# A change to a kernel

A Trainium2 kernel in Tile for eight cores. Each change is traced through the code before it is run; then its result is given, and at the end why.

## The inputs

From the reference program:

~~~python
kernel_name = 'mk_seq_preln_d1_jaxref_r8_4b14d4'
_drawn_inputs = setup_float32
def setup_float32(seed: int=0):
    np.random.seed(seed)
    _w = jnp.asarray
    def _L0_attn_setup():
        import jax, jax.numpy as jnp
        import numpy as np
        HEADS = 16
        def _fm(t):
            return jax.nn.elu(t) + 1.0
        key = jax.random.key(0)
        ks = jax.random.split(key, 9)
        B, N, D = (4, 1024, 128)
        s = 1.0 / np.sqrt(D)
        return {'x': jax.random.normal(ks[0], (B, N, D), dtype=jnp.float32), 'wq': jax.random.normal(ks[1], (D, D), dtype=jnp.float32) * s, 'bq': jnp.zeros((D,), dtype=jnp.float32), 'wk': jax.random.normal(ks[2], (D, D), dtype=jnp.float32) * s, 'bk': jnp.zeros((D,), dtype=jnp.float32), 'wv': jax.random.normal(ks[3], (D, D), dtype=jnp.float32) * s, 'bv': jnp.zeros((D,), dtype=jnp.float32), 'wo': jax.random.normal(ks[4], (D, D), dtype=jnp.float32) * s, 'bo': jnp.zeros((D,), dtype=jnp.float32)}
    _L0_attn_in = _L0_attn_setup()
    def _L0_ffn_setup():
        import jax, jax.numpy as jnp
        import numpy as np
        B, S, D, E, F = (2, 256, 128, 8, 512)
        key = jax.random.key(0)
        ks = jax.random.split(key, 4)
        return {'hidden_states': jax.random.normal(ks[0], (B, S, D), dtype=jnp.float32), 'Wr': jax.random.normal(ks[1], (D, E), dtype=jnp.float32) * (1.0 / np.sqrt(D)), 'W1': jax.random.normal(ks[2], (E, D, F), dtype=jnp.float32) * (1.0 / np.sqrt(D)), 'b1': jnp.zeros((E, F), dtype=jnp.float32), 'W2': jax.random.normal(ks[3], (E, F, D), dtype=jnp.float32) * (1.0 / np.sqrt(F)), 'b2': jnp.zeros((E, D), dtype=jnp.float32)}
    _L0_ffn_in = _L0_ffn_setup()
    _d = {'L0_attn_x': _L0_attn_in['x'], 'L0_attn_wq': _L0_attn_in['wq'], 'L0_attn_bq': _L0_attn_in['bq'], 'L0_attn_wk': _L0_attn_in['wk'], 'L0_attn_bk': _L0_attn_in['bk'], 'L0_attn_wv': _L0_attn_in['wv'], 'L0_attn_bv': _L0_attn_in['bv'], 'L0_attn_wo': _L0_attn_in['wo'], 'L0_attn_bo': _L0_attn_in['bo'], 'L0_ffn_Wr': _L0_ffn_in['Wr'], 'L0_ffn_W1': _L0_ffn_in['W1'], 'L0_ffn_b1': _L0_ffn_in['b1'], 'L0_ffn_W2': _L0_ffn_in['W2'], 'L0_ffn_b2': _L0_ffn_in['b2']}
    _x0 = _d['L0_attn_x']
    _d['L0_attn_x'] = jax.random.normal(jax.random.fold_in(jax.random.key(0), 1), (4, 512, 128), dtype=_x0.dtype)
    del _x0
    return _d
def setup_float32(seed=0):
    import zlib
    import numpy as np
    out = dict(_drawn_inputs(seed))
    spreads = {'L0_attn_bq': (0.0, 2.0),
     'L0_attn_bk': (0.0, 2.0),
     'L0_attn_bv': (0.0, 0.1),
     'L0_attn_bo': (0.0, 0.1),
     'L0_ffn_b1': (0.0, 0.314),
     'L0_ffn_b2': (0.0, 0.1)}
    factors = {}
    for name, (base, spread) in spreads.items():
        noise = np.random.default_rng([zlib.crc32(name.encode()), seed]).standard_normal(out[name].shape)
        drawn = base * np.exp(spread * noise) if base else spread * noise
        out[name] = jnp.asarray(drawn.astype(out[name].dtype))
    for name, factor in factors.items():
        out[name] = (out[name] * factor).astype(out[name].dtype)
    return out
def setup_inputs():
    return {k: jnp.asarray(v).astype(jnp.bfloat16) for k, v in setup_float32(0).items()}
~~~

## The kernel

This version passes the check below.

~~~python
from concourse import bass, libnrt, mybir
F32 = mybir.dt.float32
BF = mybir.dt.bfloat16
U32 = mybir.dt.uint32
I32 = mybir.dt.int32
ACT = mybir.ActivationFunctionType
ALU = mybir.AluOpType
AX = mybir.AxisListType
ENG = mybir.EngineType
CAP = 64
def input_shard_spec():
    return {"L0_attn_x": (("core_a", "core_b"), None, None)}
def kernel(tc, ins, outs):
    nc = tc.nc
    out = outs[0]
    W = {k.replace("L0_attn_", "").replace("L0_ffn_", ""): v[tuple(slice(None) for _ in v.shape)] for k, v in ins.items()}
    V, S, T, G, Y = nc.vector, nc.scalar, nc.tensor, nc.gpsimd, nc.sync
    with tc.sbuf_pool(name="sb", bufs=1) as sb, tc.psum_pool(name="ps", bufs=1) as ps:
        def st(shape, dt=BF, name=None):
            return sb.tile(shape, dt, name=name, tag=name)
        def bank(b, shape, name, dt=F32):
            return ps.tile(shape, dt, name=name, tag=f"b{b}")
        with tc.manual_schedule(engines={ENG.PE, ENG.Activation, ENG.DVE, ENG.Pool, ENG.SP}):
            body(tc, nc, W, V, S, T, G, Y, st, bank, out)
def body(tc, nc, W, V, S, T, G, Y, st, bank, out):
    xa = st([128, 4, 128], name="xa")
    wkvq = st([128, 384], name="wkvq")
    wr = st([128, 8], name="wr")
    wo = st([128, 128], name="wo")
    bo = st([128, 1], name="bo")
    w1 = st([128, 8, 512], name="w1")
    w2 = st([128, 8, 512], name="w2")
    bkq = st([128, 256], name="bkq")
    b1 = st([128, 512], name="b1")
    b2 = st([128, 128], name="b2")
    row = st([128, 2, 8], name="row")
    vb1 = st([128, 256], name="vb1")
    Y.dma_start(out=xa[:], in_=W["x"][0].rearrange("(p j) d -> p j d", j=4))
    S.dma_start(out=wkvq[:, 0:128], in_=W["wk"])
    ones = st([128, 128], name="ones")
    eights = st([128, 128], name="eights")
    V.memset(ones[:], 1.0)
    V.memset(bkq[:], 0.0)
    V.memset(bkq[0:2, :], 1.0)
    V.memset(b1[:], 0.0)
    V.memset(b2[:], 0.0)
    ones4 = ones[:].unsqueeze(1).broadcast_to([128, 4, 128])
    Y.dma_start(out=bkq[0:1, 0:128], in_=W["bk"].unsqueeze(0))
    S.dma_start(out=wkvq[:, 256:384], in_=W["wq"])
    S.preload_act_table_set("natural_log_exp_and_others")
    Y.dma_start(out=bkq[0:1, 128:256], in_=W["bq"].unsqueeze(0))
    Y.dma_start(out=wo[:], in_=W["wo"])
    Y.dma_start(out=wr[:], in_=W["Wr"])
    Y.dma_start(out=wkvq[:, 128:256], in_=W["wv"])
    Y.dma_start(out=b1[0:8, :], in_=W["b1"])
    Y.dma_start(out=b2[0:8, :], in_=W["b2"])
    Y.dma_start(out=w1[:], in_=W["W1"].rearrange("e d f -> d e f"))
    Y.dma_start(out=w2[:], in_=W["W2"].rearrange("e (p c) d -> p e (c d)", c=4))
    epsc = st([128, 1], F32, name="epsc")
    epsz = st([128, 1], F32, name="epsz")
    neg1 = st([128, 1], F32, name="neg1")
    V.memset(epsc[:], 1e-5)
    V.memset(neg1[:], -1.0)
    V.memset(epsz[:], 1e-6)
    CW = st([128, 272], name="CW")
    C, ident = CW[:, 0:128], CW[:, 128:256]
    G.affine_select(ident, ones[:], [[-1, 128]], ALU.is_equal, 0.0, base=0, channel_multiplier=1)
    G.dma_start(out=vb1[:, 0:128], in_=W["bv"].unsqueeze(0).broadcast_to([128, 128]))
    G.dma_start(out=bo[:], in_=W["bo"].unsqueeze(1))
    hpl = G.partition_id() % 2
    G.memset(vb1[:, 128:256], 1.0)
    bm = st([128, 128], name="bm")
    bmt = st([128, 128], name="bmt")
    G.affine_select(bmt[:].rearrange("p (a b) -> p a b", b=8), ones[:].rearrange("p (a b) -> p a b", b=8),
                    [[-8, 16], [0, 8]], ALU.is_ge, 0.0, base=0, channel_multiplier=1)
    G.affine_select(bm[:].rearrange("p (a b) -> p a b", b=8), bmt[:].rearrange("p (a b) -> p a b", b=8),
                    [[8, 16], [0, 8]], ALU.is_ge, 0.0, base=7, channel_multiplier=-1)
    every = [st([128, 8, 128], name=f"every{t}") for t in range(2)]
    V.tensor_scalar(C, ident, 1.0 / 128, None, ALU.subtract)
    V.memset(eights[:], 8.0)
    def spin(b, n, k=4):
        warm = bank(b, [128, 512], f"warm{nc.next_id()}")
        for _ in range(n):
            T.matmul(warm[:, 0:128 * k], ones[:], ones4[:, 0:k, :], start=True, stop=True)
    pT = [bank((1, 5)[g], [128, 2, 128], f"pT{g}", BF) for g in range(2)]
    pcwk = bank(0, [128, 128], "pcwk")
    pbk = bank(2, [128, 128], "pbk")
    pcwv = bank(6, [128, 256], "pcwv")
    wc = st([128, 384], name="wc")
    bk1 = st([128, 128], F32, name="bk1")
    stt = st([128, 4, 6], F32, name="stt")
    mv = st([128, 4, 2], F32, name="mv")
    lnv = st([128, 4], F32, name="lnv")
    rs = st([128, 4], F32, name="rs")
    rso = st([128, 2], name="rso")
    xT = st([128, 4, 128], name="xT")
    xs = st([128, 4, 128], name="xs")
    xoT = st([128, 2, 128], name="xoT")
    u1 = st([128, 4, 128], F32, name="u1")
    ek = st([128, 4, 128], name="ek")
    kf = st([128, 4, 128], name="kf")
    spin(7, 5, 4)
    for j in range(2):
        T.transpose(pT[0][:, j, :], xa[:, j, :], ident)
    T.matmul(pcwk[:], C, wkvq[:, 0:128], start=True, stop=True)
    for j in range(2):
        T.transpose(pT[1][:, j, :], xa[:, 2 + j, :], ident)
    T.matmul(pbk[:], ones[:], bkq[:, 0:128], start=True, stop=True)
    spin(7, 1, 2)
    for j in range(4):
        V.bn_stats(stt[:, j, :], xa[:, j, :])
    for j in range(4):
        V.bn_aggr(mv[:, j, :], stt[:, j, :])
    V.tensor_copy(xT[:, 2:4, :], pT[1][:])
    S.copy(xT[:, 0:2, :], pT[0][:])
    S.copy(wc[:, 0:128], pcwk[:])
    S.activation(lnv[:], mv[:, :, 1], ACT.Ln, bias=epsc[:], scale=1.0)
    S.copy(bk1[:], pbk[:])
    S.activation(rs[:], lnv[:], ACT.Exp, scale=-0.5)
    pkk = [bank((3, 4)[g], [128, 2, 128], f"pkk{g}") for g in range(2)]
    for i in range(2):
        T.matmul(pkk[0][:, i, :], xT[:, i, :], wc[:, 0:128], start=True, stop=True)
    for i in range(2):
        T.matmul(pkk[1][:, i, :], xT[:, 2 + i, :], wc[:, 0:128], start=True, stop=True)
    T.matmul(pcwv[:, 128:256], C, wkvq[:, 256:384], start=True, stop=True)
    spin(7, 1, 4)
    G.tensor_copy(xoT[:], xT[:, bass.ds(hpl, 2, step=2), :])
    G.tensor_copy(rso[:], rs[:, bass.ds(hpl, 2, step=2)])
    def k_in(j):
        V.scalar_tensor_tensor(u1[:, j, :], pkk[j // 2][:, j % 2, :], rs[:, j:j + 1], bk1[:], ALU.mult, ALU.add)
    def k_exp(g):
        S.activation(ek[:, 2 * g:2 * g + 2, :], u1[:, 2 * g:2 * g + 2, :], ACT.Exp, bias=neg1[:], scale=1.0)
    def k_out(E, g):
        sl = slice(2 * g, 2 * g + 2)
        E.scalar_tensor_tensor(kf[:, sl, :], ek[:, sl, :], 1.0, u1[:, sl, :], ALU.min, ALU.max)
    def x_norm(j):
        G.tensor_scalar(xs[:, j, :], xa[:, j, :], rs[:, j:j + 1], None, ALU.mult)
    for j in range(4):
        k_in(j)
    for j in range(2, 4):
        x_norm(j)
    for j in range(2):
        S.activation(xs[:, j, :], xa[:, j, :], ACT.Copy, scale=rs[:, j:j + 1])
    k_exp(0)
    S.copy(wc[:, 256:384], pcwv[:, 128:256])
    k_exp(1)
    prs = bank(1, [128, 2, 128], "prs")
    pwT = bank(0, [128, 128], "pwT", BF)
    woT = st([128, 128], name="woT")
    pset = bank(2, [128, 8], "pset")
    xnT = st([128, 2, 128], name="xnT")
    pq = bank(5, [128, 2, 128], "pq")
    eq_ = st([128, 2, 128], name="eq_")
    qT = st([128, 2, 128], name="qT")
    WO = st([128, 264], name="WO")
    for t in range(2):
        T.matmul(prs[:, t, :], rso[:, t:t + 1].broadcast_to([128, 128]), ident, start=True, stop=True)
    T.matmul(pq[:], bkq[:, 128:256], ones4[:, 0:2, :], start=True, stop=False)
    T.matmul(pset[:], C, wr[:], start=True, stop=True)
    T.transpose(pwT[:], wo[:], ident)
    V.tensor_tensor(xnT[:], xoT[:], prs[:], ALU.mult)
    V.tensor_copy(CW[:, 256:264], pset[:])
    spin(7, 1, 4)
    T.matmul(pq[:], wc[:, 256:384], xnT[:], start=False, stop=True)
    T.matmul(pcwv[:, 0:128], C, wkvq[:, 128:256], start=True, stop=True)
    spin(7, 1, 1)
    k_out(V, 0)
    S.activation(eq_[:], pq[:], ACT.Exp, bias=neg1[:], scale=1.0)
    k_out(V, 1)
    V.tensor_tensor(CW[:, 264:272], pset[:], CW[:, 256:264], ALU.subtract)
    S.copy(woT[:], pwT[:])
    S.copy(wc[:, 128:256], pcwv[:, 0:128])
    V.scalar_tensor_tensor(qT[:], eq_[:], 1.0, pq[:], ALU.min, ALU.max)
    G.tensor_copy(WO[:, 128:256], wo[:])
    G.memset(row[:], 0.0)
    G.iota(row[0:1], [[0, 2], [1, 8]], base=-256, channel_multiplier=0, allow_small_or_imprecise_dtypes=True)
    io8 = st([128, 2, 8], U32, name="io8")
    G.iota(io8[:], [[0, 2], [1, 8]], base=0, channel_multiplier=0)
    up = st([128, 128], name="up")
    G.affine_select(up[:], eights[:], [[1, 128]], ALU.is_gt, 0.0, base=0, channel_multiplier=-1)
    ohs = st([128, 8, CAP], name="ohs")
    G.affine_select(ohs[:], ones[:, 0:CAP].unsqueeze(1).broadcast_to([128, 8, CAP]), [[1, 8], [0, CAP]], ALU.is_equal, 0.0,
                    base=0, channel_multiplier=-1)
    iosl = st([128, 8, CAP], name="iosl")
    G.iota(iosl[:], [[1, 8], [8, CAP]], base=-256, channel_multiplier=0, allow_small_or_imprecise_dtypes=True)
    iocol = st([128, 4], F32, name="iocol")
    G.iota(iocol[0:CAP, :], [[2, 4]], base=-256, channel_multiplier=8, allow_small_or_imprecise_dtypes=True)
    G.iota(iocol[CAP:128, :], [[2, 4]], base=-255, channel_multiplier=8, allow_small_or_imprecise_dtypes=True)
    pM = bank(7, [128, 128], "pM")
    pk0 = bank(4, [128, 128], "pk0")
    pk1 = bank(3, [128, 128], "pk1")
    MT = st([128, 128], name="MT")
    BD = st([128, 2, 128], name="BD")
    pset2 = bank(2, [128, 136], "pset2")
    for j in range(2):
        T.matmul(pM[:], xs[:, j, :], kf[:, j, :], start=(j == 0), stop=False)
    for i in range(2):
        T.matmul(pk1[:], kf[:, i, :], vb1[:, 128:256], start=(i == 0), stop=False)
    for i in range(2):
        T.matmul(pk0[:], kf[:, i, :], vb1[:, 0:128], start=(i == 0), stop=False)
    for j in range(2, 4):
        T.matmul(pM[:], xs[:, j, :], kf[:, j, :], start=False, stop=(j == 3))
    for i in range(2, 4):
        T.matmul(pk1[:], kf[:, i, :], vb1[:, 128:256], start=False, stop=(i == 3))
    for i in range(2, 4):
        T.matmul(pk0[:], kf[:, i, :], vb1[:, 0:128], start=False, stop=False)
    T.matmul(pset2[:, 0:128], woT[:], CW[:, 0:128], start=True, stop=True)
    T.matmul(pset2[:, 128:136], woT[:], CW[:, 256:264], start=True, stop=False)
    T.matmul(pset2[:, 128:136], woT[:], CW[:, 264:272], start=False, stop=True)
    S.copy(MT[:], pM[:])
    S.copy(WO[:, 0:128], pset2[:, 0:128])
    S.copy(WO[:, 256:264], pset2[:, 128:136])
    V.tensor_tensor(BD[:, 1, :], pk1[:], bm[:], ALU.mult)
    T.matmul(pk0[:], MT[:], wc[:, 128:256], start=False, stop=True)
    V.tensor_tensor(BD[:, 0, :], pk0[:], bm[:], ALU.mult)
    p2 = bank(0, [128, 2, 256], "p2")
    pl = bank(6, [128, 2, 8], "pl")
    lz = st([128, 2, 128], F32, name="lz")
    zz = st([128, 2, 128], F32, name="zz")
    sc = st([128, 2, 128], name="sc")
    bob = bo[:].broadcast_to([128, 128])
    pden = bank(5, [128, 2, 128], "pden")
    pnum = bank(1, [128, 2, 128], "pnum")
    for t in range(2):
        T.matmul(pden[:, t, :], BD[:, 1, :], qT[:, t, :], start=True, stop=True)
    for t in range(2):
        T.matmul(pnum[:, t, :], BD[:, 0, :], qT[:, t, :], start=True, stop=True)
    for t in range(2):
        S.activation(lz[:, t, :], pden[:, t, :], ACT.Ln, bias=epsz[:], scale=1.0)
    for t in range(2):
        S.activation(zz[:, t, :], lz[:, t, :], ACT.Exp, scale=-1.0)
    for t in range(2):
        T.matmul(p2[:, t, :], xoT[:, t, :], CW[:, 0:256], start=(t == 0), stop=False, skip_group_check=True)
    for t in range(2):
        T.matmul(pl[:, t, :], xoT[:, t, :], CW[:, 256:264], start=(t == 0), stop=False, skip_group_check=True)
        T.matmul(pl[:, t, :], xoT[:, t, :], CW[:, 264:272], start=False, stop=False, skip_group_check=True)
    for t in range(2):
        T.matmul(p2[:, t, :], bob, CW[:, 0:256], start=False, stop=False, skip_group_check=True)
        T.matmul(pl[:, t, :], bob, CW[:, 256:264], start=False, stop=False, skip_group_check=True)
        T.matmul(pl[:, t, :], bob, CW[:, 264:272], start=False, stop=False, skip_group_check=True)
    spin(4, 1, 4)
    pcm = bank(7, [128, 24], "pcm")
    T.matmul(pcm[:, 0:16], ones[:], row[:].rearrange("p a b -> p (a b)"), start=True, stop=False, skip_group_check=True)
    for t in range(2):
        V.tensor_tensor(sc[:, t, :], pnum[:, t, :], zz[:, t, :], ALU.mult)
    for t in range(2):
        T.matmul(pl[:, t, :], sc[:, t, :], WO[:, 256:264], start=False, stop=True, skip_group_check=True)
        T.matmul(p2[:, t, :], sc[:, t, :], WO[:, 0:256], start=False, stop=True, skip_group_check=True)
    sq = st([128, 2, 128], name="sq")
    ssq = st([128, 2], F32, name="ssq")
    ln2 = st([128, 2], F32, name="ln2")
    rn2 = st([128, 2], F32, name="rn2")
    hr = st([128, 2], F32, name="hr")
    l8 = st([128, 2, 8], F32, name="l8")
    ix = st([128, 2, 8], U32, name="ix")
    eqn = st([128, 2, 8], name="eqn")
    dl = st([128, 2, 8], F32, name="dl")
    vj = st([128, 2, 8], F32, name="vj")
    v = st([128, 2], F32, name="v")
    vb = st([128, 2], name="vb")
    x2c = st([128, 2, 128], name="x2c")
    x2g = st([128, 2, 128], F32, name="x2g")
    identF = st([128, 128], F32, name="identF")
    G.tensor_copy(identF[:], ident)
    P = [st([128, 2, 4, CAP], name=f"P{q}") for q in range(2)]
    PT = st([128, 4, 2, 128], name="PT")
    spin(4, 2, 4)
    for t in range(2):
        S.activation(sq[:, t, :], p2[:, t, 0:128], ACT.Square, accum_out=ssq[:, t:t + 1])
    for t in range(2):
        V.max(l8[:, t, :], pl[:, t, :])
    for t in range(2):
        V.max_index(ix[:, t, :], l8[:, t, :], pl[:, t, :])
    V.tensor_tensor(eqn[:], io8[:], ix[:, :, 0:1].broadcast_to([128, 2, 8]), ALU.is_equal)
    V.tensor_copy(x2c[:], p2[:, :, 0:128])
    T.matmul(pcm[:, 0:8], up[:], eqn[:, 0, :], start=False, stop=True, skip_group_check=True)
    T.matmul(pcm[:, 8:16], up[:], eqn[:, 1, :], start=False, stop=False, skip_group_check=True)
    T.matmul(pcm[:, 8:16], eights[:], eqn[:, 0, :], start=False, stop=True, skip_group_check=True)
    T.matmul(pcm[:, 16:24], eights[:], eqn[:, 0, :], start=False, stop=False, skip_group_check=True)
    T.matmul(pcm[:, 16:24], eights[:], eqn[:, 1, :], start=False, stop=True, skip_group_check=True)
    S.activation(ln2[:], ssq[:], ACT.Ln, bias=epsc[:], scale=1.0 / 128)
    S.activation(rn2[:], ln2[:], ACT.Exp, scale=-0.5)
    S.preload_act_table_set("gelu_and_others")
    for t in range(2):
        V.scalar_tensor_tensor(vj[:, t, :], pcm[:, 8 * t:8 * t + 8], 1.0, eqn[:, t, :], ALU.mult, ALU.mult, accum_out=v[:, t:t + 1])
    for q in range(2):
        for t in range(2):
            V.tensor_scalar(P[q][:, t], iosl[:, 4 * q:4 * q + 4, :], v[:, t:t + 1], rn2[:, t:t + 1], ALU.is_equal, ALU.mult)
    G.tensor_copy(vb[:], v[:])
    pre = [bank(b, [128, 2, 4, CAP], f"pre{b}") for b in (4, 2, 3)]
    def hidden_bias(i, dst):
        for k in range(2):
            c = 2 * (i % 2) + k
            T.matmul(dst[:, k], b1[:, c::4], ohs[:, 4 * (i // 2):4 * (i // 2) + 4, :], start=(k == 0), stop=False, skip_group_check=True)
    def hidden(i, dst, src):
        for k in range(2):
            c = 2 * (i % 2) + k
            for j in range(4):
                e = 4 * (i // 2) + j
                T.matmul(dst[:, k, j, :], w1[:, e, c::4], src[:, e, :], start=False, stop=True, skip_group_check=True)
    def slot_bias(dst, firsts):
        for g in range(4):
            T.matmul(dst[g], ohs[:, 2 * g:2 * g + 2, :].rearrange("p a b -> p (a b)"), b2[:],
                     start=(g in firsts), stop=False, skip_group_check=True)
    def project(q, dst, src, c):
        for j in range(4):
            e = 4 * q + j
            T.matmul(dst[e // 2][CAP * (e % 2):CAP * (e % 2) + CAP, :], src[:, c, j, :], w2[:, e, 128 * c:128 * c + 128],
                     start=False, stop=(c == 3), skip_group_check=True)
    for i in range(3):
        hidden_bias(i, pre[i])
    pg = [bank((5, 1)[q], [128, 4, CAP], f"pg{q}") for q in range(2)]
    xe = st([128, 8, CAP], name="xe")
    for q in range(2):
        for t in range(2):
            T.matmul(pg[q][:], x2c[:, t, :], P[q][:, t], start=(t == 0), stop=(t == 1))
    pvr = bank(7, [128, 2, 128], "pvr")
    cm = st([128, 1], F32, name="cm")
    flag = st([1, 1], I32, name="flag")
    ALLE = (ENG.PE, ENG.Activation, ENG.DVE, ENG.Pool, ENG.SP)
    regs = nc.alloc_registers("passes", engines=ALLE)
    reg = {r.engine: r for r in regs}
    def load_flag(e):
        nc.reg_load(reg[e], flag[0:1, 0:1])
    V.tensor_copy(xe[:, 0:4, :], pg[0][:])
    S.copy(xe[:, 4:8, :], pg[1][:])
    V.tensor_tensor(dl[:], pl[:], l8[:, :, 0:1].broadcast_to([128, 2, 8]), ALU.subtract)
    V.tensor_scalar(hr[:], rn2[:], 0.5, None, ALU.mult)
    V.tensor_tensor(dl[:], dl[:], hr[:].unsqueeze(2).broadcast_to([128, 2, 8]), ALU.mult)
    V.tensor_reduce(cm[:], pcm[:, 16:24], AX.X, ALU.max)
    V.tensor_copy(flag[:], cm[0:1, :])
    load_flag(ENG.Pool)
    load_flag(ENG.SP)
    pre.append(bank(6, [128, 2, 4, CAP], "pre6"))
    for t in range(2):
        T.matmul(pvr[:, t, :], vb[:, t:t + 1].broadcast_to([128, 128]), ident, start=True, stop=True)
    th = st([128, 2, 8], F32, name="th")
    S.activation(th[:], dl[:], ACT.Tanh)
    for t in range(2):
        G.memset(every[t][:], 0.0)
    h = [st([128, 4, 4, CAP], name=f"h{q}") for q in range(2)]
    osb = st([128, 4, 128], name="osb")
    poA = bank(5, [128, 2, 128], "poA")
    poB = [bank((1, 4)[g], [128, 128], f"poB{g}") for g in range(2)]
    po = [poA[:, 0, :], poA[:, 1, :], poB[0][:], poB[1][:]]
    for i in range(4):
        if i == 3:
            hidden_bias(3, pre[3])
        hidden(i, pre[i], xe)
        if i < 3:
            S.activation(h[i // 2][:, 2 * (i % 2):2 * (i % 2) + 2], pre[i][:], ACT.Gelu)
        if i == 1:
            load_flag(ENG.Activation)
    for k in range(2):
        S.activation(h[1][:, 2 + k], pre[3][:, k], ACT.Gelu)
    slot_bias(po, (0, 2, 3))
    for c in range(4):
        project(0, po, h[0], c)
    es = st([128, 2], F32, name="es")
    ta = st([128, 2, 8], F32, name="ta")
    tb = st([128, 2, 8], F32, name="tb")
    pmx = st([128, 2], F32, name="pmx")
    vr = st([128, 2, 128], name="vr")
    def match(g, dst, codes):
        V.tensor_scalar(dst[:, g], codes[:], iocol[:, g:g + 1], None, ALU.is_equal)
    V.tensor_copy(vr[:], pvr[:])
    V.tensor_scalar(ta[:], th[:], -1.0, 1.0, ALU.mult, ALU.add)
    match(0, PT, vr)
    V.reciprocal(ta[:], ta[:])
    match(1, PT, vr)
    load_flag(ENG.DVE)
    V.scalar_tensor_tensor(tb[:], th[:], 1.0, ta[:], ALU.add, ALU.mult)
    match(2, PT, vr)
    V.tensor_reduce(es[:], tb[:], AX.X, ALU.add)
    match(3, PT, vr)
    V.reciprocal(pmx[:], es[:])
    for t in range(2):
        V.tensor_scalar(x2g[:, t, :], p2[:, t, 128:256], es[:, t:t + 1], None, ALU.mult)
    V.tensor_copy(osb[:, 0:2, :], poA[:])
    y = st([128, 2, 128], name="y")
    yp = [bank((0, 7)[t], [128, 128], f"yp{t}") for t in range(2)]
    def combine(q, dst, tokens, slots):
        for t in range(2):
            for g in (2 * q, 2 * q + 1):
                T.matmul(dst[t][:], tokens[:, g, t, :], slots[:, g, :], start=False, stop=(g == 3), skip_group_check=True)
    for c in range(3):
        project(1, po, h[1], c)
    for t in range(2):
        T.matmul(yp[t][:], identF[:], x2g[:, t, :], start=True, stop=False, skip_group_check=True)
    project(1, po, h[1], 3)
    combine(0, yp, PT, osb)
    S.copy(osb[:, 3, :], po[3])
    V.tensor_copy(osb[:, 2, :], po[2])
    combine(1, yp, PT, osb)
    load_flag(ENG.PE)
    fv = nc.snap(regs, min_val=0, max_val=8 * 256)
    vq = st([128, 2], F32, name="vq")
    vlo = st([128, 2], F32, name="vlo")
    vqb = st([128, 2], name="vqb")
    def more():
        V.tensor_scalar(vq[:], vq[:], -8.0 * CAP, None, ALU.add)
        V.tensor_scalar(vlo[:], vq[:], -256.0, -2048.0, ALU.is_lt, ALU.mult)
        V.tensor_tensor(vqb[:], vq[:], vlo[:], ALU.add)
        for q in range(2):
            for t in range(2):
                V.tensor_scalar(P[q][:, t], iosl[:, 4 * q:4 * q + 4, :], vq[:, t:t + 1], rn2[:, t:t + 1], ALU.is_equal, ALU.mult)
        xe2 = st([128, 8, CAP], name="xe2")
        pg2 = bank(2, [128, 8, CAP], "pg2")
        for q in range(2):
            for t in range(2):
                T.matmul(pg2[:, 4 * q:4 * q + 4, :], x2c[:, t, :], P[q][:, t], start=(t == 0), stop=(t == 1))
        V.tensor_copy(xe2[:], pg2[:])
        h2 = [st([128, 4, 4, CAP], name=f"h2{q}") for q in range(2)]
        for i in range(4):
            pr = bank((3, 6)[i % 2], [128, 2, 4, CAP], f"pr{i}")
            hidden_bias(i, pr)
            hidden(i, pr, xe2)
            S.activation(h2[i // 2][:, 2 * (i % 2):2 * (i % 2) + 2], pr[:], ACT.Gelu)
        PT2 = st([128, 4, 2, 128], name="PT2")
        vr2 = st([128, 2, 128], name="vr2")
        pv2 = bank(2, [128, 2, 128], "pv2")
        for t in range(2):
            T.matmul(pv2[:, t, :], vqb[:, t:t + 1].broadcast_to([128, 128]), ident, start=True, stop=True)
        V.tensor_copy(vr2[:], pv2[:])
        for g in range(4):
            match(g, PT2, vr2)
        po2 = bank(3, [128, 4, 128], "po2")
        pos = [po2[:, g, :] for g in range(4)]
        slot_bias(pos, (0,))
        for q in range(2):
            for c in range(4):
                project(q, pos, h2[q], c)
        osb2 = st([128, 4, 128], name="osb2")
        V.tensor_copy(osb2[:], po2[:])
        for q in range(2):
            combine(q, yp, PT2, osb2)
    with tc.If(fv > 8 * CAP):
        V.tensor_copy(vq[:], v[:])
        with tc.For_i(1, (fv + (8 * CAP - 1)) // (8 * CAP), 1):
            more()
    V.tensor_scalar(y[:, 0, :], yp[0][:], pmx[:, 0:1], None, ALU.mult)
    S.activation(y[:, 1, :], yp[1][:], ACT.Copy, scale=pmx[:, 1:2])
    with tc.collective(replica_groups=[list(range(8))], shared_outs=[every[0][:], every[1][:]], sems=2) as cc:
        for arm in tc.SwitchCoreId([ENG.Pool]):
            r = arm.logical % 8
            root = libnrt.PhysicalAddress.from_phys(
                libnrt.logical_to_physical_core_id(arm.logical - r, arm.node_id_4), node_id=arm.node_id_4)
            mask = libnrt.get_dma_mask_from_physical(arm.pa.phys, root.phys)
            for t in range(2):
                cc.remote_dma(every[t][:, r, :], y[:, t, :], remote_sem=cc.sems[t], pid=root.pnc,
                              routing_id=root.rid, dma_engine_mask=mask)
            if r == 0:
                for t in range(2):
                    cc.wait_inc(cc.sems[t], 96, acquire=[every[t][:]])
    for t in range(2):
        Y.dma_start(out=out.rearrange("b (p t h) d -> t p b (h d)", h=2, t=2)[t],
                    in_=every[t][:].rearrange("p (b h) d -> p b (h d)", h=2))
~~~

## The check

Each version is built for the chip and then run in the instruction-level simulator with its race detector on. The run must end, and the outputs must be finite and agree with the reference within bounds. A version can fail by a data race, a semaphore race, a deadlock, NaN or inf, wrong values, a read of memory that it has not written, or a refusal by the build. The simulator fills memory that was never written with NaN and refuses most reads of bytes that still belong to an earlier tile. Tile gives a tile its slot at its first write; tiles of one tag take their slots in the order in which the code first writes them, while other ready work may be reordered; a deadlock over slots is found when the kernel is built.

## Change 1, to the kernel above

~~~diff
--- before.py
+++ after.py
@@ -62,6 +62,8 @@
     V.memset(epsc[:], 1e-5)
     V.memset(neg1[:], -1.0)
     V.memset(epsz[:], 1e-6)
+    capb = st([128, 1], F32, name="capb")
+    V.memset(capb[:], -8.0 * CAP)
     CW = st([128, 272], name="CW")
     C, ident = CW[:, 0:128], CW[:, 128:256]
     G.affine_select(ident, ones[:], [[-1, 128]], ALU.is_equal, 0.0, base=0, channel_multiplier=1)
@@ -214,7 +216,9 @@
     T.matmul(pk0[:], MT[:], wc[:, 128:256], start=False, stop=True)
     V.tensor_tensor(BD[:, 0, :], pk0[:], bm[:], ALU.mult)
     p2 = bank(0, [128, 2, 256], "p2")
-    pl = bank(6, [128, 2, 8], "pl")
+    plv = bank(6, [128, 16 + 256], "plv")
+    pl = plv[:, 0:16].rearrange("p (t e) -> p t e", t=2)
+    pvr = plv[:, 16:272].rearrange("p (t n) -> p t n", t=2)
     lz = st([128, 2, 128], F32, name="lz")
     zz = st([128, 2, 128], F32, name="zz")
     sc = st([128, 2, 128], name="sc")
@@ -249,6 +253,7 @@
     sq = st([128, 2, 128], name="sq")
     ssq = st([128, 2], F32, name="ssq")
     ln2 = st([128, 2], F32, name="ln2")
+    over = st([128, 1], F32, name="over")
     rn2 = st([128, 2], F32, name="rn2")
     hr = st([128, 2], F32, name="hr")
     l8 = st([128, 2, 8], F32, name="l8")
@@ -259,7 +264,7 @@
     v = st([128, 2], F32, name="v")
     vb = st([128, 2], name="vb")
     x2c = st([128, 2, 128], name="x2c")
-    x2g = st([128, 2, 128], F32, name="x2g")
+    x2s = st([128, 2, 128], F32, name="x2s")
     identF = st([128, 128], F32, name="identF")
     G.tensor_copy(identF[:], ident)
     P = [st([128, 2, 4, CAP], name=f"P{q}") for q in range(2)]
@@ -272,14 +277,16 @@
     for t in range(2):
         V.max_index(ix[:, t, :], l8[:, t, :], pl[:, t, :])
     V.tensor_tensor(eqn[:], io8[:], ix[:, :, 0:1].broadcast_to([128, 2, 8]), ALU.is_equal)
-    V.tensor_copy(x2c[:], p2[:, :, 0:128])
+    V.tensor_tensor(dl[:], pl, l8[:, :, 0:1].broadcast_to([128, 2, 8]), ALU.subtract)
     T.matmul(pcm[:, 0:8], up[:], eqn[:, 0, :], start=False, stop=True, skip_group_check=True)
     T.matmul(pcm[:, 8:16], up[:], eqn[:, 1, :], start=False, stop=False, skip_group_check=True)
     T.matmul(pcm[:, 8:16], eights[:], eqn[:, 0, :], start=False, stop=True, skip_group_check=True)
     T.matmul(pcm[:, 16:24], eights[:], eqn[:, 0, :], start=False, stop=False, skip_group_check=True)
     T.matmul(pcm[:, 16:24], eights[:], eqn[:, 1, :], start=False, stop=True, skip_group_check=True)
     S.activation(ln2[:], ssq[:], ACT.Ln, bias=epsc[:], scale=1.0 / 128)
+    S.copy(x2c[:], p2[:, :, 0:128])
     S.activation(rn2[:], ln2[:], ACT.Exp, scale=-0.5)
+    S.activation(sq[:, 0, 0:8], pcm[:, 16:24], ACT.Relu, bias=capb[:], scale=1.0, accum_out=over[:])
     S.preload_act_table_set("gelu_and_others")
     for t in range(2):
         V.scalar_tensor_tensor(vj[:, t, :], pcm[:, 8 * t:8 * t + 8], 1.0, eqn[:, t, :], ALU.mult, ALU.mult, accum_out=v[:, t:t + 1])
@@ -298,10 +305,11 @@
             for j in range(4):
                 e = 4 * (i // 2) + j
                 T.matmul(dst[:, k, j, :], w1[:, e, c::4], src[:, e, :], start=False, stop=True, skip_group_check=True)
-    def slot_bias(dst, firsts):
-        for g in range(4):
-            T.matmul(dst[g], ohs[:, 2 * g:2 * g + 2, :].rearrange("p a b -> p (a b)"), b2[:],
-                     start=(g in firsts), stop=False, skip_group_check=True)
+    def slot_bias(dst, g0, firsts):
+        for k in range(len(dst)):
+            g = g0 + k
+            T.matmul(dst[k], ohs[:, 2 * g:2 * g + 2, :].rearrange("p a b -> p (a b)"), b2[:],
+                     start=(k in firsts), stop=False, skip_group_check=True)
     def project(q, dst, src, c):
         for j in range(4):
             e = 4 * q + j
@@ -309,94 +317,41 @@
                      start=False, stop=(c == 3), skip_group_check=True)
     for i in range(3):
         hidden_bias(i, pre[i])
+    poA = bank(7, [128, 2, 128], "poA")
+    slot_bias((poA[:, 0, :], poA[:, 1, :]), 0, (0,))
     pg = [bank((5, 1)[q], [128, 4, CAP], f"pg{q}") for q in range(2)]
     xe = st([128, 8, CAP], name="xe")
     for q in range(2):
         for t in range(2):
             T.matmul(pg[q][:], x2c[:, t, :], P[q][:, t], start=(t == 0), stop=(t == 1))
-    pvr = bank(7, [128, 2, 128], "pvr")
-    cm = st([128, 1], F32, name="cm")
-    flag = st([1, 1], I32, name="flag")
+    for t in range(2):
+        T.matmul(pvr[:, t, :], vb[:, t:t + 1].broadcast_to([128, 128]), ident, start=False, stop=True, skip_group_check=True)
     ALLE = (ENG.PE, ENG.Activation, ENG.DVE, ENG.Pool, ENG.SP)
-    regs = nc.alloc_registers("passes", engines=ALLE)
-    reg = {r.engine: r for r in regs}
-    def load_flag(e):
-        nc.reg_load(reg[e], flag[0:1, 0:1])
+    regs = nc.alloc_registers("over", engines=ALLE)
+    for r in regs:
+        nc.reg_load(r, over[0:1, 0:1].bitcast(I32))
     V.tensor_copy(xe[:, 0:4, :], pg[0][:])
     S.copy(xe[:, 4:8, :], pg[1][:])
-    V.tensor_tensor(dl[:], pl[:], l8[:, :, 0:1].broadcast_to([128, 2, 8]), ALU.subtract)
     V.tensor_scalar(hr[:], rn2[:], 0.5, None, ALU.mult)
     V.tensor_tensor(dl[:], dl[:], hr[:].unsqueeze(2).broadcast_to([128, 2, 8]), ALU.mult)
-    V.tensor_reduce(cm[:], pcm[:, 16:24], AX.X, ALU.max)
-    V.tensor_copy(flag[:], cm[0:1, :])
-    load_flag(ENG.Pool)
-    load_flag(ENG.SP)
-    pre.append(bank(6, [128, 2, 4, CAP], "pre6"))
-    for t in range(2):
-        T.matmul(pvr[:, t, :], vb[:, t:t + 1].broadcast_to([128, 128]), ident, start=True, stop=True)
     th = st([128, 2, 8], F32, name="th")
-    S.activation(th[:], dl[:], ACT.Tanh)
-    for t in range(2):
-        G.memset(every[t][:], 0.0)
-    h = [st([128, 4, 4, CAP], name=f"h{q}") for q in range(2)]
-    osb = st([128, 4, 128], name="osb")
-    poA = bank(5, [128, 2, 128], "poA")
-    poB = [bank((1, 4)[g], [128, 128], f"poB{g}") for g in range(2)]
-    po = [poA[:, 0, :], poA[:, 1, :], poB[0][:], poB[1][:]]
-    for i in range(4):
-        if i == 3:
-            hidden_bias(3, pre[3])
-        hidden(i, pre[i], xe)
-        if i < 3:
-            S.activation(h[i // 2][:, 2 * (i % 2):2 * (i % 2) + 2], pre[i][:], ACT.Gelu)
-        if i == 1:
-            load_flag(ENG.Activation)
-    for k in range(2):
-        S.activation(h[1][:, 2 + k], pre[3][:, k], ACT.Gelu)
-    slot_bias(po, (0, 2, 3))
-    for c in range(4):
-        project(0, po, h[0], c)
     es = st([128, 2], F32, name="es")
     ta = st([128, 2, 8], F32, name="ta")
     tb = st([128, 2, 8], F32, name="tb")
     pmx = st([128, 2], F32, name="pmx")
     vr = st([128, 2, 128], name="vr")
-    def match(g, dst, codes):
-        V.tensor_scalar(dst[:, g], codes[:], iocol[:, g:g + 1], None, ALU.is_equal)
-    V.tensor_copy(vr[:], pvr[:])
-    V.tensor_scalar(ta[:], th[:], -1.0, 1.0, ALU.mult, ALU.add)
-    match(0, PT, vr)
-    V.reciprocal(ta[:], ta[:])
-    match(1, PT, vr)
-    load_flag(ENG.DVE)
-    V.scalar_tensor_tensor(tb[:], th[:], 1.0, ta[:], ALU.add, ALU.mult)
-    match(2, PT, vr)
-    V.tensor_reduce(es[:], tb[:], AX.X, ALU.add)
-    match(3, PT, vr)
-    V.reciprocal(pmx[:], es[:])
-    for t in range(2):
-        V.tensor_scalar(x2g[:, t, :], p2[:, t, 128:256], es[:, t:t + 1], None, ALU.mult)
-    V.tensor_copy(osb[:, 0:2, :], poA[:])
-    y = st([128, 2, 128], name="y")
-    yp = [bank((0, 7)[t], [128, 128], f"yp{t}") for t in range(2)]
-    def combine(q, dst, tokens, slots):
-        for t in range(2):
-            for g in (2 * q, 2 * q + 1):
-                T.matmul(dst[t][:], tokens[:, g, t, :], slots[:, g, :], start=False, stop=(g == 3), skip_group_check=True)
-    for c in range(3):
-        project(1, po, h[1], c)
-    for t in range(2):
-        T.matmul(yp[t][:], identF[:], x2g[:, t, :], start=True, stop=False, skip_group_check=True)
-    project(1, po, h[1], 3)
-    combine(0, yp, PT, osb)
-    S.copy(osb[:, 3, :], po[3])
-    V.tensor_copy(osb[:, 2, :], po[2])
-    combine(1, yp, PT, osb)
-    load_flag(ENG.PE)
-    fv = nc.snap(regs, min_val=0, max_val=8 * 256)
     vq = st([128, 2], F32, name="vq")
     vlo = st([128, 2], F32, name="vlo")
     vqb = st([128, 2], name="vqb")
+    left = st([1, 1], I32, name="left")
+    def match(g, dst, codes):
+        V.tensor_scalar(dst[:, g], codes[:], iocol[:, g:g + 1], None, ALU.is_equal)
+    def gate():
+        V.tensor_scalar(ta[:], th[:], -1.0, 1.0, ALU.mult, ALU.add)
+        V.reciprocal(ta[:], ta[:])
+        V.scalar_tensor_tensor(tb[:], th[:], 1.0, ta[:], ALU.add, ALU.mult)
+        V.tensor_reduce(es[:], tb[:], AX.X, ALU.add)
+        V.reciprocal(pmx[:], es[:])
     def more():
         V.tensor_scalar(vq[:], vq[:], -8.0 * CAP, None, ALU.add)
         V.tensor_scalar(vlo[:], vq[:], -256.0, -2048.0, ALU.is_lt, ALU.mult)
@@ -405,40 +360,97 @@
             for t in range(2):
                 V.tensor_scalar(P[q][:, t], iosl[:, 4 * q:4 * q + 4, :], vq[:, t:t + 1], rn2[:, t:t + 1], ALU.is_equal, ALU.mult)
         xe2 = st([128, 8, CAP], name="xe2")
-        pg2 = bank(2, [128, 8, CAP], "pg2")
+        pg2 = bank(5, [128, 8, CAP], "pg2")
         for q in range(2):
             for t in range(2):
                 T.matmul(pg2[:, 4 * q:4 * q + 4, :], x2c[:, t, :], P[q][:, t], start=(t == 0), stop=(t == 1))
         V.tensor_copy(xe2[:], pg2[:])
         h2 = [st([128, 4, 4, CAP], name=f"h2{q}") for q in range(2)]
         for i in range(4):
-            pr = bank((3, 6)[i % 2], [128, 2, 4, CAP], f"pr{i}")
+            pr = bank((1, 5)[i % 2], [128, 2, 4, CAP], f"pr{i}")
             hidden_bias(i, pr)
             hidden(i, pr, xe2)
             S.activation(h2[i // 2][:, 2 * (i % 2):2 * (i % 2) + 2], pr[:], ACT.Gelu)
         PT2 = st([128, 4, 2, 128], name="PT2")
         vr2 = st([128, 2, 128], name="vr2")
-        pv2 = bank(2, [128, 2, 128], "pv2")
+        pv2 = bank(1, [128, 2, 128], "pv2")
         for t in range(2):
             T.matmul(pv2[:, t, :], vqb[:, t:t + 1].broadcast_to([128, 128]), ident, start=True, stop=True)
         V.tensor_copy(vr2[:], pv2[:])
         for g in range(4):
             match(g, PT2, vr2)
-        po2 = bank(3, [128, 4, 128], "po2")
+        po2 = bank(5, [128, 4, 128], "po2")
         pos = [po2[:, g, :] for g in range(4)]
-        slot_bias(pos, (0,))
+        slot_bias(pos, 0, (0,))
         for q in range(2):
             for c in range(4):
                 project(q, pos, h2[q], c)
         osb2 = st([128, 4, 128], name="osb2")
         V.tensor_copy(osb2[:], po2[:])
-        for q in range(2):
-            combine(q, yp, PT2, osb2)
-    with tc.If(fv > 8 * CAP):
+        yp2 = bank(1, [128, 2, 128], "yp2")
+        for t in range(2):
+            for g in range(4):
+                T.matmul(yp2[:, t, :], PT2[:, g, t, :], osb2[:, g, :], start=(g == 0), stop=(g == 3))
+        yg2 = st([128, 2, 128], name="yg2")
+        for t in range(2):
+            V.tensor_scalar(yg2[:, t, :], yp2[:, t, :], pmx[:, t:t + 1], None, ALU.mult)
+        for t in range(2):
+            T.matmul(p2[:, t, 128:256], ident, yg2[:, t, :], start=False, stop=True, skip_group_check=True)
+    fv = nc.snap(regs, min_val=0, max_val=2**31 - 1)
+    with tc.If(fv > 0):
+        S.activation(th[:], dl[:], ACT.Tanh)
+        gate()
+        V.tensor_copy(left[:], over[0:1, :])
         V.tensor_copy(vq[:], v[:])
-        with tc.For_i(1, (fv + (8 * CAP - 1)) // (8 * CAP), 1):
+        lv = nc.values_load(left[0:1, 0:1], min_val=1, max_val=8 * 256)
+        with tc.For_i(0, (lv + (8 * CAP - 1)) // (8 * CAP), 1):
             more()
-    V.tensor_scalar(y[:, 0, :], yp[0][:], pmx[:, 0:1], None, ALU.mult)
+    S.activation(th[:], dl[:], ACT.Tanh)
+    for t in range(2):
+        G.memset(every[t][:], 0.0)
+    pre.append(bank(6, [128, 2, 4, CAP], "pre6"))
+    h = [st([128, 4, 4, CAP], name=f"h{q}") for q in range(2)]
+    osb = st([128, 4, 128], name="osb")
+    poB = [bank((5, 1)[g], [128, 128], f"poB{g}") for g in range(2)]
+    po = [poA[:, 0, :], poA[:, 1, :], poB[0][:], poB[1][:]]
+    for i in range(4):
+        if i == 3:
+            hidden_bias(3, pre[3])
+        hidden(i, pre[i], xe)
+        if i < 3:
+            S.activation(h[i // 2][:, 2 * (i % 2):2 * (i % 2) + 2], pre[i][:], ACT.Gelu)
+    for k in range(2):
+        S.activation(h[1][:, 2 + k], pre[3][:, k], ACT.Gelu)
+    slot_bias(po[2:4], 2, (0, 1))
+    for c in range(4):
+        project(0, po, h[0], c)
+    V.tensor_copy(vr[:], pvr)
+    V.tensor_scalar(ta[:], th[:], -1.0, 1.0, ALU.mult, ALU.add)
+    match(0, PT, vr)
+    V.reciprocal(ta[:], ta[:])
+    match(1, PT, vr)
+    V.scalar_tensor_tensor(tb[:], th[:], 1.0, ta[:], ALU.add, ALU.mult)
+    V.tensor_copy(x2s[:, 0, :], p2[:, 0, 128:256])
+    V.tensor_reduce(es[:], tb[:], AX.X, ALU.add)
+    match(2, PT, vr)
+    V.reciprocal(pmx[:], es[:])
+    V.tensor_scalar(x2s[:, 1, :], p2[:, 1, 128:256], es[:, 1:2], None, ALU.mult)
+    match(3, PT, vr)
+    V.tensor_copy(osb[:, 0:2, :], poA[:])
+    y = st([128, 2, 128], name="y")
+    yp = [bank((4, 2)[t], [128, 128], f"yp{t}") for t in range(2)]
+    for c in range(3):
+        project(1, po, h[1], c)
+    T.matmul(yp[1][:], identF[:], x2s[:, 1, :], start=True, stop=False, skip_group_check=True)
+    project(1, po, h[1], 3)
+    for q in range(2):
+        if q == 1:
+            S.copy(osb[:, 3, :], po[3])
+            V.tensor_copy(osb[:, 2, :], po[2])
+        for t in range(2):
+            for g in (2 * q, 2 * q + 1):
+                T.matmul(yp[t][:], PT[:, g, t, :], osb[:, g, :], start=(g == 0 and t == 0), stop=(g == 3), skip_group_check=True)
+    V.scalar_tensor_tensor(y[:, 0, :], yp[0][:], pmx[:, 0:1], x2s[:, 0, :], ALU.mult, ALU.add)
     S.activation(y[:, 1, :], yp[1][:], ACT.Copy, scale=pmx[:, 1:2])
     with tc.collective(replica_groups=[list(range(8))], shared_outs=[every[0][:], every[1][:]], sems=2) as cc:
         for arm in tc.SwitchCoreId([ENG.Pool]):
~~~

### Trace

1. The diff, in order.
- `capb`: a [128,1] F32 tile holding -512.
- Bank 6: `plv` [128,272] F32 replaces `pl`; columns 0:16 become `pl` and 16:272 become `pvr`.
- `over` added; `x2s` replaces `x2g`.
- `dl` subtract moves up; the `x2c` copy moves from DVE to ACT; an ACT Relu over `pcm[:, 16:24]` fills `over`.
- `slot_bias` gains `g0`; `poA` moves to bank 7 and is biased early.
- `pvr` matmuls become `start=False`; the flag registers now load the bits of `over`.
- The `If` moves ahead of the main FFN; its tiles use banks 1 and 5, and its result is added into `p2[:, t, 128:256]`.
- After it: `pre6` in bank 6, `poB` in banks 5 and 1, `yp` in banks 4 and 2, and a new ending for `y[:, 0]`.

2. `plv` takes 272*4 = 1088 bytes, inside one 2 KiB bank. Are the written bits right for `pvr` with `start=False`? The first `pl` matmul at t=0 has `start=(t == 0)`. By the Trainium skill's PSUM page, it clears the bits of the whole bank in the written quadrants, here all four. The remaining `pl` matmuls set only columns 0:16. The first `pvr` writes at t=0 and t=1 cover disjoint columns with clear bits, so each overwrites. Old `pcwv` data in those columns is not added.

3. Readers of `pl`: `V.max`, `V.max_index` and the moved `dl` subtract, all on DVE. They use `pl` as a view, and `pl[:, t, :]` still has shape [128,8]. `l8` is complete before `dl` is formed, and `dl` is declared above. No `pl[:]` reader remains after the `pvr` matmuls. PE writing `pvr` beside a DVE read in bank 6 would collide physically, but both are accesses of the one tile `plv`, and Tile serializes two engines in one bank of a tensor.

4. `pcm` now has an ACT reader, `S.activation(sq[:, 0, 0:8], pcm[:, 16:24], ACT.Relu, ...)`, and a DVE reader, `vj`, in bank 7. Can they overlap? Different columns of a bank still collide on the chip; both go through the tile `pcm`, so the same bank-level dependency orders them. Relu's bias `capb` is written by the DVE memset near the top. The bf16 output goes into `sq`, whose Square output nobody reads, while the sum goes to F32 `over`. The Trainium skill lists relu as filler in every table set, so no unwanted table is needed.

5. Value of `over`: columns 16:24 hold 8*count, since `eights` multiplies both `eqn` halves. Hence `over` = sum over experts of max(8*count-512, 0). All partitions agree. At count 64 it is 0.0, with integer bits 0; at count 65 it is 8.0, with positive bits. The maximum is 8*256-512 = 1536.0, whose bits are below 2^31. Thus `fv > 0` is exactly "some expert has more than CAP tokens". All five registers are loaded before `nc.snap`.

6. Trip count if taken: `left` is the integer of `over`, 8 to 1536, and `(lv + 511)//512` gives 1 to 3. The former loop ran ceil(max/512)-1 trips; the sum of excesses is at least the largest excess, so no pass is missing. Example: counts 150 and 106 give 688+336 = 1024, two trips; the largest excess 688 needs two. A surplus trip matches no slots: codes below -256 are equal to no `iosl` value, and `vlo` drives the rounded copy lower.

7. Who fills `pmx` before `more()` reads it? Within the branch Tanh writes `th`, and `gate()` writes `ta`, `tb`, `es`, `pmx`. The later path writes all of these again in full, so an untaken branch leaves nothing unwritten.

8. The loop's `p2` matmuls use bf16 `ident` and `yg2` with `start=False`. Bits in 128:256 are set by the earlier projection, so they add. `yg2` is already scaled by `pmx`. Finally `y0 = yp0*pmx + p2`, and `y1 = (p2*es + sum)*pmx`, with `pmx = 1/es`. Both equal residual plus gated FFN. `x2s` is read after the branch, so it includes the extra passes.

9. Slots in banks 1 and 5: `pg[0]` and `pg[1]` are copied to `xe` before the branch. Inside, bank 5 goes pg2, pr1, pr3, po2; bank 1 goes pr0, pr2, pv2, yp2. Each earlier tile has its reader before the next write: `V.tensor_copy(xe2[:], pg2[:])`, the Gelus, `vr2`, `osb2`, `yg2`. `poB` follows the branch. `pre[0..2]` in 4, 2, 3 and `poA` in 7 are untouched by the branch.

10. Bank 6 looks dangerous: `hidden_bias(3, pre[3])` appears in the code before `V.tensor_copy(vr[:], pvr)`, the last read of `plv`. Is there a cycle? PE stops at that bias until `vr` is copied. The copy is the first DVE instruction after the branch and needs only the `pvr` matmuls, issued on PE before the branch. It waits for no Gelu, no `h` and no `po`. DVE can proceed while PE waits, so the edge goes one way and there is no deadlock.

11. Bank 7: `poA` first write follows the Relu and `vj` reads of `pcm` in code. Neither depends on `poA`. `slot_bias` at k=0 starts the bank; k=1 finds clear bits and overwrites. The later call passes `po[2:4]`, g0=2, firsts (0,1): g=2 and 3, one start in each separate `poB` bank. `project(0)` accumulates on the early bias.

12. `yp`: bank 2 starts from `identF` times `x2s[:, 1]` after Gelu has read `pre[1]`; bank 4 starts at q=0, t=0, g=0 after Gelu of `pre[0]`. For t=1, all combine matmuls accumulate. The `y[:, 0]` instruction has one PSUM tensor, `yp[0]`, one SBUF tensor, `x2s`, and an SBUF scalar, which is legal for VectorE.

13. The `x2c` copy on ACT reads `p2` after Square on the same engine and precedes `pg`. The collective and its waits are unchanged; `every` is still zeroed before sending. SBUF growth is small.

14. No fault is found. The riskiest access is the `pre6` write over `plv`, closed by `V.tensor_copy(vr[:], pvr)` depending only on earlier PE work. Residual doubt lies in the builder's handling of tiles first written inside the branch and of `nc.values_load` there, which no printed line contradicts. The forecast is that the check passes.

Verdict before the run: it passes the check (chance of passing: 77 in 100).

### Result

The version passed the check.

## Why change 1 passed

A near version read memory that it had not written, or went out of bounds:

~~~text
concourse.bass_interp.WorkerFailure: Worker process crashed during simulation: 1 (exit code 1), 2 (exit code 1), 3 (exit code 1), 4 (exit code 1), 5 (exit code 1), 6 (exit code 1), 7 (exit code 1), 8 (exit code 1)
Worker 1 raised RuntimeError: Attempt to read data for sbuf tensor osb_621 (id: 96) accessed memory that's uninitialized
(The other workers' errors are in this exception's `raised`, and on stderr.)
~~~

From that version to this one:

~~~diff
--- before.py
+++ after.py
@@ -445,9 +445,10 @@
     project(1, po, h[1], 3)
     for q in range(2):
+        if q == 1:
+            S.copy(osb[:, 3, :], po[3])
+            V.tensor_copy(osb[:, 2, :], po[2])
         for t in range(2):
             for g in (2 * q, 2 * q + 1):
                 T.matmul(yp[t][:], PT[:, g, t, :], osb[:, g, :], start=(g == 0 and t == 0), stop=(g == 3), skip_group_check=True)
-    S.copy(osb[:, 3, :], po[3])
-    V.tensor_copy(osb[:, 2, :], po[2])
     V.scalar_tensor_tensor(y[:, 0, :], yp[0][:], pmx[:, 0:1], x2s[:, 0, :], ALU.mult, ALU.add)
     S.activation(y[:, 1, :], yp[1][:], ACT.Copy, scale=pmx[:, 1:2])
~~~

The easiest place to break is the last accumulation into `yp`. The matmuls for `q == 1` read `osb[:, 2, :]` and `osb[:, 3, :]`, which are filled only after `project(1, ...)` has finished `po[2]` and `po[3]`. In this version `S.copy(osb[:, 3, :], po[3])` and `V.tensor_copy(osb[:, 2, :], po[2])` stand under `if q == 1:`, ahead of those matmuls, so Tile records a read after a write and makes PE wait.

The near version has both copies after the whole `for q` loop. Its matmuls with g = 2 and g = 3 then come before any write of those slices. Only `V.tensor_copy(osb[:, 0:2, :], poA[:])` precedes them, so half of `osb` is never-written memory, and the message names `osb_621` as uninitialized. The message does not name the instruction; the matmul at g = 2 is the likely reader.

The rule comes from the code and the message: dependencies follow the order in which the code writes and reads, and a read placed before its only write has nothing to wait for. The kernel before the change was protected by the same order: both copies stand between `combine(0, yp, PT, osb)` and `combine(1, yp, PT, osb)`.

On a chip. No chip run of this version is shown, and a pass in the simulator leaves that open.

The trace in hindsight. The forecast was right, but no step checked the place where the near version broke. Step 12 covers the `yp` starts and "for t=1, all combine matmuls accumulate", yet never asks who writes `osb[:, 2, :]` and `osb[:, 3, :]` before g = 2 and g = 3 read them. Steps 2, 5, 10 and 11 closed real risks in banks 6 and 7 and in the flag.

Recounted: 1088 bytes for `plv`; a largest `over` of 1536; two trips for counts 150 and 106.

The build's acceptance of `nc.values_load` and of tiles first written inside the branch, left open in step 14, is settled. Whether the overflow branch ran is not shown.

To carry over. When a helper such as `combine` is inlined into a loop, check for each slice the loop reads that its copy stands earlier in the code than that trip, not merely somewhere before the final output.
